# A change to a kernel

A Trainium2 kernel in raw Bass. Each change is traced through the code before it is run; then its result is given, and at the end why.

## The inputs

The reference program's inputs, by name, type and shape:

~~~text
L0_attn_x: float32 [8, 512, 128]
L0_attn_w_q: float32 [128, 1024]
L0_attn_w_kv: float32 [128, 2048]
L0_attn_w_out: float32 [1024, 128]
L0_attn_b_out: float32 [128]
L0_attn_sort_w: float32 [1, 12, 128, 64]
L0_ffn_attn_nw: float32 [128]
L0_ffn_attn_nb: float32 [128]
L0_ffn_wg: float32 [128, 8]
L0_ffn_inter_w: float32 [8, 128, 512]
L0_ffn_inter_b: float32 [8, 512]
L0_ffn_output_w: float32 [8, 512, 128]
L0_ffn_output_b: float32 [8, 128]
L0_ffn_res_inter_w: float32 [128, 512]
L0_ffn_res_inter_b: float32 [512]
L0_ffn_res_output_w: float32 [512, 128]
L0_ffn_res_output_b: float32 [128]
L0_ffn_res_coef: float32 [128, 2]
~~~

## The kernel

This version passes the check below. Parts that the changes do not touch are left out, as marked.

~~~python
from contextlib import ExitStack
import concourse.bass as bass
from concourse import mybir
F32 = mybir.dt.float32
BF16 = mybir.dt.bfloat16
I32 = mybir.dt.int32
ALU = mybir.AluOpType
ACT = mybir.ActivationFunctionType
AX_X = mybir.AxisListType.X
P = 128
TILES = 32
D = 128
DH = 64
# ... lines 14 to 17 left out
W = 8
SEQ = BUCKETS * W
TURNS = 4
TOK = 2 * SEQ
CHUNKS = 4
UNITS = 16
GROUPS = 8
WIN = 10 * W
WIDE = 12 * W
PAD = W + SEQ + 3 * W
EXPERTS = 8
# ... lines 29 to 43 stand in the diff
    nc.vector.tensor_scalar(mean, a, 0.5, None, ALU.mult)
# ... lines 45 to 58 stand in the diff
    steps = []
    for c in chunks:
# ... lines 61 to 84 left out
        if nxt:
            steps += [("own keys", nxt)] + four("kr", nxt)
        if nxt == 3 and following:
# ... lines 88 to 94 stand in the diff
            [("logits", 0), ("logits", 1), ("R",)] + [("q", 0, n) for n in four])
class Banks:
    def __init__(self, steps, base, it=None, per_turn=None):
        self.order = [s for s in steps if s[0] in EMPTIED_BY]
        self.base, self.it, self.per_turn = base, it, per_turn
# ... lines 100 to 106 left out
    def value(self, which, n):
        v = self.base[which] + n
# ... lines 109 to 115 stand in the diff
        return ctx.enter_context(nc.psum_tensor(name, [P, cols], F32))
    def sem(name):
        return ctx.enter_context(nc.semaphore(name))
# ... lines 119 to 140 left out
    ident = sb("ident", P)
# ... lines 142 to 145 left out
    probs = sb("probs", GROUPS * 24)
# ... lines 147 to 154 stand in the diff
    ps_e = psum("ps_e", 1024)
    ps_o = psum("ps_o", 512)
    x_loaded = [sem(f"x_loaded{i}") for i in range(TURNS)]
    w_qkv_loaded = sem("w_qkv_loaded")
    sort_loaded = sem("sort_loaded")
    out_loaded = sem("out_loaded")
# ... lines 161 to 166 stand in the diff
    xt_full = sem("xt_full")
    xt_done = sem("xt_done")
# ... lines 169 to 174 left out
    work_dve = sem("work_dve")
# ... lines 176 to 193 left out
    e_full = sem("e_full")
# ... lines 195 to 202 stand in the diff
    per_turn = Banks(TURN, before_first).count
    def first_banks():
        return Banks(FIRST, before_first)
    def turn_banks(it):
        return Banks(TURN, before_turns, it, per_turn)
    def last_banks():
        return Banks(LAST, {k: before_turns[k] + (TURNS - 1) * per_turn[k] for k in per_turn})
# ... lines 210 to 214 left out
    def bank(banks, job):
        o = banks.nth[job][0] % 2 * 512
        return work[:, o:o + 512]
    block = ctx.enter_context(nc.Block())
    @block.sync
    def _(sp):
# ... lines 221 to 234 left out
        def local_values(banks):
            emptied(sp, banks, ("v", 0, 3))
            for b in range(2):
                for g in range(GROUPS):
                    lo = 1 if g == 0 else 0
                    hi = 9 if g == GROUPS - 1 else 10
# ... lines 241 to 252 stand in the diff
                                 view(v_re, 8 * g, 8, 0, [[256, W], [1, 256]])).then_inc(mixed_loaded, 16)
            if following:
                local_values(banks)
# ... lines 256 to 263 stand in the diff
        def link(ins):
            done[0] += 1
            ins.then_inc(pool_chain, 1)
            pool.wait_ge(pool_chain, done[0])
# ... lines 268 to 273 stand in the diff
        nc.gpsimd.memset(q_diag[:, :], 0.0).then_inc(consts_ready, 1)
# ... lines 275 to 277 left out
        for p0 in (0, 64):
            v = mask_sort[p0:p0 + 64, :].rearrange("p (u t) -> p u t", t=W)
            link(nc.gpsimd.affine_select(out=v, in_=v, compare_op=ALU.is_ge, fill=0.0, base=0,
                                         pattern=[[-8, 8], [0, 8]], channel_multiplier=1))
# ... lines 282 to 292 left out
            link(nc.gpsimd.affine_select(out=last, in_=last, compare_op=ALU.is_ge, fill=OUT_OF_SEQUENCE,
                                         base=55, pattern=[[0, W]], channel_multiplier=-1))
        nc.gpsimd.memset(stat[:, :], 0.0).then_inc(consts_ready, 1)
        pool.wait_ge(out_loaded, 32)
        for i in range(TURNS):
            pool.wait_ge(xn_ready, 2 * i + 2)
            xv = xg[:, PART * i:PART * (i + 1), :]
            nc.gpsimd.tensor_tensor(xv, xv, view(bias_out, 0, P, 0, [[0, PART], [1, D]]), ALU.add).then_inc(x_biased, 1)
        def turn(it, steps, banks):
            for step in steps:
# ... lines 303 to 308 stand in the diff
                    if u:
                        pool.wait_ge(e_full, it * UNITS + u)
                    if u < 4:
                        shape, src, m = (GROUPS, 4, 24), [[24, GROUPS], [0, 4], [1, 24]], (mask_loc, [[0, GROUPS], [24, 4], [1, 24]])
                    else:
                        shape, src, m = (2 * GROUPS, W, W), [[W, 2 * GROUPS], [0, W], [1, W]], (mask_sort, [[0, 2 * GROUPS], [W, W], [1, W]])
                    n = shape[0] * shape[1] * shape[2]
                    nc.gpsimd.tensor_tensor(p_wide[:, 0:n].rearrange("p (a m b) -> p a m b", m=shape[1], b=shape[2]),
                                            view(probs, 0, P, 0, src), view(m[0], 0, P, 0, m[1]),
                                            ALU.mult).then_inc(p_spread, 1)
        with pool.Fori(0, TURNS - 1) as it:
            turn(it, TURN, turn_banks(it))
        turn(TURNS - 1, LAST, last_banks())
    @block.scalar
# ... lines 323 to 329 stand in the diff
            dst = xn_cur[:, n * 512:n * 512 + 512] if n < 2 else xn_t[:, (n - 2) * 512:(n - 1) * 512]
            nc.scalar.copy(dst, work[:, (n % 2) * 512:(n % 2) * 512 + 512]).then_inc(xt_done, 1)
        def turn(it, steps, banks):
            def empty(job, dst, src):
                full(act, banks, job)
                nc.scalar.copy(dst, src).then_inc(work_act, 1)
            for step in steps:
# ... lines 337 to 342 stand in the diff
                    g = step[1]
                    empty(step, feats_t[:, g * 512:g * 512 + 512], bank(banks, step))
                elif kind == "R":
# ... lines 346 to 411 left out
    def _(dve):
        done = [0]
        def link(ins):
            done[0] += 1
            ins.then_inc(dve_chain, 1)
# ... lines 417 to 430 stand in the diff
                                    ALU.add).then_inc(xsum_ready, 1)
        def turn(it, steps, banks):
# ... lines 433 to 438 stand in the diff
            def sort_matrix():
                lw = [bank(banks, ("logits", g))[:, 0:(b - a) * 64].rearrange("p (h v) -> p h v", v=BUCKETS)
# ... lines 441 to 481 left out
            def probabilities(u):
                k = 24 if u < 4 else 16
                sv3 = shifted[:, 0:GROUPS * k].rearrange("p (g k) -> p g k", k=k)
                dve.wait_ge(exped, it * UNITS + (u + 1))
                nc.vector.tensor_reduce(stat[:, GROUPS:2 * GROUPS], sv3, AX_X, ALU.add).then_inc(sum_done, 1)
                dve.wait_ge(sum_done, it * UNITS + (u + 1))
                nc.vector.reciprocal(stat[:, 2 * GROUPS:3 * GROUPS], stat[:, GROUPS:2 * GROUPS]).then_inc(inv_done, 1)
                dve.wait_ge(inv_done, it * UNITS + (u + 1))
                if u:
# ... lines 491 to 499 stand in the diff
                    probabilities(step[1])
                elif step[0] == "own keys":
# ... lines 502 to 504 left out
                elif step[0] == "kr":
                    c, n = step[1:]
                    pp, half = divmod(n, 2)
                    full(dve, banks, step)
                    nc.vector.tensor_copy(view(keys_t, 0, P, pp * 16 * P + 64 + half * 4, [[1, 4], [P, 16], [8, 8]]),
                                          bank(banks, step).rearrange("p (t g u) -> p t g u", t=4, g=16)).then_inc(work_dve, 1)
                elif step[0] == "next x":
                    dve.wait_ge(cur_ready, it + 1)
                    bucket_sums()
# ... lines 514 to 521 stand in the diff
        normalise(1)
        dve.wait_ge(consts_ready, 1)
# ... lines 524 to 532 left out
    def _(pe):
# ... lines 534 to 701 left out
        pe.wait_ge(xt_done, TILES // 4)
        pe.wait_ge(out_loaded, 32)
# ... lines 704 to 710 stand in the diff
        return ctx.enter_context(nc.psum_tensor(name, [P, cols], F32))
    def sem(name):
# ... lines 713 to 725 stand in the diff
    res_w1 = sb("res_w1", INTER)
    res_w2 = sb("res_w2", CH * D)
    w1 = [sb(f"w1_{i}", INTER) for i in range(2)]
    w2 = [sb(f"w2_{i}", CH * D) for i in range(2)]
    b2 = sb("b2", E * D)
    res_b2 = sb("res_b2", D)
    vecs = sb("vecs", D)
    cols = sb("cols", VEC)
    ident = sb("ident_b", P)
    before = sb("before", P, BF16)
    ones = sb("ones", P, BF16)
# ... lines 737 to 744 stand in the diff
    chosen = sb("chosen", TILES * E)
    chosen_bf = sb("chosen_bf", TILES * E, BF16)
    s = {n: sb(n, TILES) for n in ("gmax", "cmax", "gsum", "csum", "top", "first", "slot", "kept", "lost", "share")}
    slot_i = sb("slot_i", TILES, I32)
# ... lines 749 to 755 stand in the diff
    moe = nc.dram_tensor("moe", (TOKENS + SLOTS, D), F32, kind="Internal").ap()
    ps_t = psum("ps_t", 1024)
    ps_h = psum("ps_h", 1024)
    ps_o = psum("ps_o_b", 1024)
    ps_g = psum("ps_g", 512)
    ps_l = psum("ps_l", 512)
    weights_in = sem("weights_in")
    gate_in = sem("gate_in")
    blank_ready = sem("blank_ready")
# ... lines 765 to 770 stand in the diff
    root_ready = sem("root_ready_b")
    y_ready = sem("y_ready")
    base_ready = sem("base_ready")
    rows_ready = sem("rows_ready")
    vecs_full = sem("vecs_full")
    vecs_done = sem("vecs_done")
    t_full = sem("t_full")
    t_done = sem("t_done")
    g_full = sem("g_full")
    shift_ready = sem("shift_ready")
    exp_ready = sem("exp_ready")
    chosen_ready = sem("chosen_ready")
    l_full = sem("l_full")
    slots_ready = sem("slots_ready")
    scattered = sem("scattered")
    h_full = sem("h_full")
    h_done = sem("h_done")
# ... lines 788 to 795 stand in the diff
    moe_in = [sem(f"moe_in{i}") for i in range(4)]
    res_added = sem("res_added")
# ... lines 798 to 806 stand in the diff
    def spread(name, n, off=0):
        return view(s[name], 0, P, off, [[1, TILES], [0, n]])
    block = ctx.enter_context(nc.Block())
    @block.sync
    def _(sp):
# ... lines 812 to 814 left out
        sp.dma_start(vecs[c_nb:c_nb + 1, :], A["attn_nb"].rearrange("(a p) -> a p", a=1)).then_inc(weights_in, 16)
        sp.dma_start(w_gate[:, 0:E], A["wg"]).then_inc(gate_in, 16)
        sp.dma_start(w_gate[:, E:E + 2], A["res_coef"]).then_inc(gate_in, 16)
        sp.dma_start(res_w1[:, :], A["res_inter_w"]).then_inc(gate_in, 16)
        sp.dma_start(res_w2[:, :].rearrange("p (c d) -> p c d", d=D),
# ... lines 820 to 858 stand in the diff
        done = [0]
        def link(ins):
# ... lines 861 to 877 stand in the diff
        nc.gpsimd.iota(counts_i[:, 0:E], pattern=[[-1, E]], base=E, channel_multiplier=0)
        link(nc.gpsimd.iota(counts_i[:, E:2 * E], pattern=[[CAP, E]], base=0, channel_multiplier=0))
# ... lines 880 to 896 stand in the diff
            pool.wait_ge(o_done, BANKS + GRP + 1 + e)
# ... lines 898 to 904 stand in the diff
            act.wait_ge(h_full, base + (c + 1))
            nc.scalar.activation(h_t[i][:, c * 512:c * 512 + 512], ps_h[:, (c % 2) * 512:(c % 2) * 512 + 512], GELU,
                                 bias=bias(c)).then_inc(h_done, 1)
# ... lines 908 to 924 stand in the diff
            for i in range(2):
                gelu_steps(act, turn * (2 * CH) + CH * i, i, lambda c: cols[:, c_rb1 + c:c_rb1 + c + 1])
        with act.Fori(0, E // 2) as turn:
            for i in range(2):
                act.wait_ge(xt_full, turn * 2 + (i + 1))
                nc.scalar.activation(xe_t[i][:, :], ps_t[:, i * 512:i * 512 + 512], ACT.Identity,
                                     scale=cols[:, c_nw:c_nw + 1], bias=cols[:, c_nb:c_nb + 1]).then_inc(xt_done, 1)
# ... lines 932 to 934 left out
    def _(dve):
        done = [0]
        def link(ins):
            done[0] += 1
# ... lines 939 to 957 stand in the diff
        nc.vector.tensor_reduce(s["gmax"][:, :], lg[:, :, 0:E], AX_X, ALU.max)
        link(nc.vector.tensor_reduce(s["cmax"][:, :], lg[:, :, E:E + 2], AX_X, ALU.max))
        nc.vector.tensor_tensor(gt[:, :, 0:E], lg[:, :, 0:E], spread("gmax", E), ALU.subtract)
        nc.vector.tensor_tensor(gt[:, :, E:E + 2], lg[:, :, E:E + 2], spread("cmax", 2), ALU.subtract).then_inc(shift_ready, 1)
# ... lines 962 to 985 left out
        link(nc.vector.tensor_tensor(s["lost"][:, :], s["kept"][:, :], spare[:, :], ALU.mult))
        link(nc.vector.tensor_tensor(s["lost"][:, :], spare[:, :], s["lost"][:, :], ALU.subtract))
        nc.vector.tensor_tensor(slot_i[:, :], s["slot"][:, :], s["lost"][:, :], ALU.add).then_inc(slots_ready, 1)
# ... lines 989 to 995 stand in the diff
                rv = res[i][:, :].rearrange("p (t d) -> p t d", d=D)
                dve.wait_ge(o_full, turn * 2 + (i + 1))
                nc.vector.tensor_tensor(rv, ps_o[:, i * 512:i * 512 + 512].rearrange("p (t d) -> p t d", d=D),
                                        view(res_b2, 0, P, 0, [[0, 4], [1, D]]), ALU.add).then_inc(o_done, 1)
                dve.wait_ge(o_done, turn * 2 + (BANKS + i + 1))
# ... lines 1001 to 1049 stand in the diff
                nc.tensor.matmul(ps_h[:, (c % 2) * 512:(c % 2) * 512 + 512], wa[:, c * P:c * P + P], moving,
                                 start=True, stop=True).then_inc(h_full, 1)
        def outer(base, passes, i, wb):
            pe.wait_ge(h_done, base + (BANKS + CH))
            pe.wait_ge(o_done, passes + 1)
            for j in range(4):
                for c in range(CH):
                    last = nc.tensor.matmul(ps_o[:, i * 512 + j * D:i * 512 + j * D + D],
# ... lines 1058 to 1090 stand in the diff
    from concourse import mybir as _mybir
# ... lines 1092 to 1103 left out
~~~

## The check

Each version is built for the chip and then run in the instruction-level simulator with its race detector on. The run must end, and the outputs must be finite and agree with the reference within bounds. A version can fail by a data race, a semaphore race, a deadlock, NaN or inf, wrong values, a read of memory that it has not written, or a refusal by the build. The simulator fills memory that was never written with NaN and refuses most reads of bytes that still belong to an earlier tile.

## Change 1, to the kernel above

~~~diff
--- before.py
+++ after.py
@@ -29,15 +29,18 @@
 CAP = 512
 INTER = 512
 OUT_OF_SEQUENCE = -1.0e30
+PART = TILES // TURNS
+ROW = D + 4
+BLOCK = PART * ROW
 def view(t, part, nparts, offset, dims):
     row = t.shape[1]
     return bass.AP(tensor=t, offset=part * row + offset, ap=[[row, nparts]] + dims)
-def layer_norm_steps(nc, link, x, stats, small, n, eps, var_ready, wait_root):
+def layer_norm_stats(nc, link, x, stats, small, n, eps, var_ready):
     for t in range(n):
         last = nc.vector.bn_stats(stats[:, 6 * t:6 * t + 6], x(t))
     link(last)
     st = stats[:, 0:6 * n].rearrange("p (t s) -> p s t", s=6)
-    mean, rstd, a, b, v = (small[:, i * TILES:i * TILES + n] for i in range(5))
+    mean, _, a, b, v = (small[:, i * PART:i * PART + n] for i in range(5))
     nc.vector.tensor_tensor(a, st[:, 1, :], st[:, 4, :], ALU.add)
     nc.vector.tensor_tensor(b, st[:, 1, :], st[:, 4, :], ALU.subtract)
     link(nc.vector.tensor_tensor(v, st[:, 2, :], st[:, 5, :], ALU.add))
@@ -45,14 +48,23 @@
     nc.vector.tensor_scalar(v, v, 1.0 / D, eps, ALU.mult, ALU.add)
     link(nc.vector.tensor_tensor(b, b, b, ALU.mult))
     nc.vector.scalar_tensor_tensor(v, b, 0.25, v, ALU.mult, ALU.add).then_inc(var_ready, 1)
-    wait_root()
+def layer_norm_scale(nc, link, small, n):
+    _, rstd, a, b, v = (small[:, i * PART:i * PART + n] for i in range(5))
     link(nc.vector.reciprocal(rstd, a))
     link(nc.vector.tensor_tensor(b, rstd, rstd, ALU.mult))
     link(nc.vector.tensor_tensor(b, b, v, ALU.mult))
     link(nc.vector.tensor_scalar(b, b, -0.5, 1.5, ALU.mult, ALU.add))
     link(nc.vector.tensor_tensor(rstd, rstd, b, ALU.mult))
+def layer_norm_rows(nc, small, out, x, n):
+    for t in range(n):
+        last = nc.vector.tensor_scalar(out(t), x(t), small[:, t:t + 1], small[:, PART + t:PART + t + 1],
+                                       ALU.subtract, ALU.mult)
+    return last
 EMPTIED_BY = {"feats": "act", "v": "act", "k": "act", "rt": "act", "q": "act", "kn": "act", "vr": "act",
               "logits": "dve", "kr": "dve", "out": "dve"}
+NORM_AFTER = {("softmax", 1): ("ffn norm", 0), ("values", 1): ("ffn root", 0), ("softmax", 3): ("ffn norm", 1),
+              ("softmax", 4): ("ffn base", 0), ("softmax", 5): ("ffn base", 1), ("values", 4): ("ffn norm", 2),
+              ("values", 5): ("ffn root", 1), ("softmax", 7): ("ffn norm", 3)}
 def plan(chunks, following):
     def four(name, c):
         return [(name, c, n) for n in range(4)]
@@ -88,7 +100,7 @@
             steps.append(("next x",))
         steps.append(("values", u))
     steps += [("out", CHUNKS - 1, 0), ("out", CHUNKS - 1, 1)]
-    return steps
+    return [s for step in steps for s in (step, NORM_AFTER.get(step)) if s]
 def first_plan():
     four = range(4)
     return ([("v", 0, n) for n in four] + [("root",)] + [("feats", g) for g in range(3)] + [("k", 0, n) for n in four] +
@@ -109,7 +121,7 @@
         return v if self.it is None else self.it * self.per_turn[which] + v
     def total(self):
         return {k: self.base[k] + self.count[k] for k in self.base}
-def attention_block(nc, ctx, x_sb, A):
+def attention_block(nc, ctx, x_sb, base_dram, A):
     def sb(name, cols, dt=F32):
         return ctx.enter_context(nc.sbuf_tensor(name, [P, cols], dt))
     def psum(name, cols):
@@ -147,8 +159,10 @@
     p_wide = sb("p_wide", GROUPS * P)
     stat = sb("stat", 3 * GROUPS)
     rstat = sb("rstat", 3 * 16)
-    bn = sb("bn", 6 * TILES)
-    ln_small = sb("ln_small", 5 * TILES)
+    bn = sb("bn", 6 * PART)
+    ln_small = sb("ln_small", 5 * PART)
+    y_tmp = sb("y_tmp", PART * D)
+    base_tmp = sb("base_tmp", PART // 2 * D)
     xn_nat = vals[1]
     work = psum("work", 1024)
     ps_s = psum("ps_s", 1024)
@@ -161,6 +175,12 @@
     ident_ready = sem("ident_ready")
     consts_ready = sem("consts_ready")
     pool_chain = sem("pool_chain")
+    norm_chain = sem("norm_chain")
+    ffn_var = sem("ffn_var")
+    ffn_root = sem("ffn_root")
+    y_ready = sem("y_ready")
+    base_ready = sem("base_ready")
+    base_stored = sem("base_stored")
     var_ready = sem("var_ready")
     root_ready = sem("root_ready")
     xn_ready = sem("xn_ready")
@@ -195,8 +215,10 @@
     e_done = sem("e_done")
     o_full = sem("o_full")
     o_done = sem("o_done")
-    xg = x_sb[:, :].rearrange("p (t d) -> p t d", d=D)
-    PART = TILES // TURNS
+    xg = x_sb[:, :].rearrange("p (t r) -> p t r", r=ROW)[:, PART:, 0:D]
+    def x_tiles(block, t, n):
+        cols = x_sb[:, bass.ds(block * BLOCK + t * ROW, n * ROW)]
+        return cols.rearrange("p (t r) -> p t r", r=ROW)[:, :, 0:D]
     FIRST, TURN, LAST = first_plan(), plan(range(CHUNKS), True), plan(range(CHUNKS), False)
     before_first = {"full": 0, "act": 0, "dve": 0}
     before_turns = Banks(FIRST, before_first).total()
@@ -241,12 +263,17 @@
                     src = BUCKETS * b + GROUPS * g - 1
                     sp.dma_start(view(vals[0], lo * W, (hi - lo) * W, (b * GROUPS + g) * 256, [[1, 256]]),
                                  view(v_nat, src + lo, hi - lo, 0, [[256, W], [1, 256]])).then_inc(loc_loaded, 16)
-        def turn(banks, following):
+        def turn(it, banks, following):
             for c in range(1, CHUNKS):
                 emptied(sp, banks, ("v", c, 3))
                 for g in range(16):
                     sp.dma_start(view(vals[c % 2], 0, 64, g * 256, [[1, 256]]),
                                  view(v_nat, 8 * g, 8, 0, [[256, W], [1, 256]])).then_inc(own_loaded, 16)
+                if c == 2:
+                    for h in range(2):
+                        sp.wait_ge(base_ready, it * 2 + (h + 1))
+                        sp.dma_start(base_dram[bass.ds(it, 1), :, h * 512:h * 512 + 512].rearrange("a p d -> p (a d)"),
+                                     base_tmp[:, :]).then_inc(base_stored, 16)
                 emptied(sp, banks, ("vr", c, 3))
                 for g in range(16):
                     sp.dma_start(view(vals[c % 2], 64, 64, g * 256, [[1, 256]]),
@@ -256,8 +283,9 @@
         sp.wait_ge(consts_ready, 1)
         local_values(first_banks())
         with sp.Fori(0, TURNS - 1) as it:
-            turn(turn_banks(it), True)
-        turn(last_banks(), False)
+            turn(it, turn_banks(it), True)
+        turn(TURNS - 1, last_banks(), False)
+        sp.wait_ge(base_stored, 32 * TURNS)
     @block.gpsimd
     def _(pool):
         done = [0]
@@ -268,6 +296,10 @@
         link(nc.gpsimd.memset(ident[:, :], 0.0))
         nc.gpsimd.affine_select(out=ident[:, :], in_=ident[:, :], compare_op=ALU.not_equal, fill=1.0,
                                 base=0, pattern=[[-1, P]], channel_multiplier=1).then_inc(ident_ready, 1)
+        nc.gpsimd.memset(x_sb[:, 0:BLOCK], 0.0)
+        link(nc.gpsimd.memset(view(x_sb, 0, P, BLOCK + D, [[ROW, TILES], [1, ROW - D]]), 0.0))
+        nc.gpsimd.iota(view(x_sb, 0, P, BLOCK + D, [[ROW, TILES]]).bitcast(I32), pattern=[[P, TILES]], base=0,
+                       channel_multiplier=1)
         nc.gpsimd.memset(vals[0][:, :], 0.0)
         nc.gpsimd.memset(keys_loc[:, :], 0.0)
         nc.gpsimd.memset(r_blk[:, :], 0.0)
@@ -303,6 +335,14 @@
                 if step[0] == "next x":
                     full(pool, banks, ("q", 3, 3))
                     nc.gpsimd.tensor_copy(xn_cur[:, :], xn_t[:, bass.ds(it * TOK, TOK)]).then_inc(cur_ready, 1)
+                elif step[0] == "ffn base":
+                    h = step[1]
+                    pool.wait_ge(y_ready, it + 1)
+                    if h:
+                        pool.wait_ge(base_stored, it * 32 + 16 * h)
+                    nc.gpsimd.tensor_tensor(base_tmp[:, :].rearrange("p (t d) -> p t d", d=D), x_tiles(it, 4 * h, 4),
+                                            y_tmp[:, h * 512:h * 512 + 512].rearrange("p (t d) -> p t d", d=D),
+                                            ALU.add).then_inc(base_ready, 1)
                 elif step[0] == "softmax":
                     u = step[1]
                     pool.wait_ge(p_ready, it * UNITS + (u + 1))
@@ -323,7 +363,7 @@
     def _(act):
         def root(i):
             act.wait_ge(var_ready, i + 1)
-            nc.scalar.activation(ln_small[:, 2 * TILES:2 * TILES + PART], ln_small[:, 4 * TILES:4 * TILES + PART],
+            nc.scalar.activation(ln_small[:, 2 * PART:3 * PART], ln_small[:, 4 * PART:5 * PART],
                                  ACT.Sqrt).then_inc(root_ready, 1)
         def transposed(n):
             act.wait_ge(xt_full, n + 1)
@@ -337,6 +377,10 @@
                 kind = step[0]
                 if kind == "root":
                     root(1)
+                elif kind == "ffn root":
+                    act.wait_ge(ffn_var, it * 2 + (step[1] + 1))
+                    nc.scalar.activation(ln_small[:, 2 * PART:3 * PART], ln_small[:, 4 * PART:5 * PART],
+                                         ACT.Sqrt).then_inc(ffn_root, 1)
                 elif kind == "feats":
                     if step[1] == 0 and steps is TURN:
                         act.wait_ge(mixed_loaded, it * 768 + 768)
@@ -417,14 +461,13 @@
             dve.wait_ge(dve_chain, done[0])
         def normalise(i):
             dve.wait_ge(x_loaded[i], 16)
-            layer_norm_steps(nc, link, lambda t: xg[:, PART * i + t, :], bn, ln_small, PART, 1e-5,
-                             var_ready, lambda: dve.wait_ge(root_ready, i + 1))
-            for t in range(PART):
-                T = PART * i + t
-                ins = nc.vector.tensor_scalar(xn_nat[:, T * D:T * D + D], xg[:, T, :], ln_small[:, t:t + 1],
-                                              ln_small[:, TILES + t:TILES + t + 1], ALU.subtract, ALU.mult)
-                if t % 4 == 3:
-                    ins.then_inc(xn_ready, 1)
+            layer_norm_stats(nc, link, lambda t: xg[:, PART * i + t, :], bn, ln_small, PART, 1e-5, var_ready)
+            dve.wait_ge(root_ready, i + 1)
+            layer_norm_scale(nc, link, ln_small, PART)
+            for half in range(2):
+                t0 = PART * i + 4 * half
+                layer_norm_rows(nc, ln_small[:, 4 * half:], lambda t: xn_nat[:, (t0 + t) * D:(t0 + t + 1) * D],
+                                lambda t: xg[:, t0 + t, :], 4).then_inc(xn_ready, 1)
             dve.wait_ge(xn_ready, 2 * i + 2)
         def bucket_sums():
             nc.vector.tensor_reduce(xsum_cur[:, :], xn_cur[:, :].rearrange("p (b w) -> p b w", w=W), AX_X,
@@ -433,6 +476,7 @@
             rmax, rsum, rinv = (rstat[:, 16 * k:16 * k + SORT_HEADS] for k in range(3))
             hs = [(0, 8), (8, 12)]
             R_LINKS = 4
+            NORM_LINKS = 2 * (3 + 5) + 1
             def rlink(k, ins):
                 ins.then_inc(r_link, 1)
                 dve.wait_ge(r_link, it * R_LINKS + (R_LINKS + k + 1))
@@ -491,9 +535,35 @@
                     dve.wait_ge(p_spread, it * UNITS + u)
                 nc.vector.tensor_tensor(probs[:, 0:GROUPS * k].rearrange("p (g k) -> p g k", k=k), sv3,
                                         view(stat, 0, P, 2 * GROUPS, [[1, GROUPS], [0, k]]), ALU.mult).then_inc(p_ready, 1)
+            norm_links = [0]
+            def norm_link(ins):
+                norm_links[0] += 1
+                ins.then_inc(norm_chain, 1)
+                dve.wait_ge(norm_chain, it * NORM_LINKS + norm_links[0])
+            def ffn_norm(k):
+                def x(t):
+                    return x_sb[:, bass.ds(it * BLOCK + t * ROW, D)]
+                def y(t):
+                    return y_tmp[:, t * D:t * D + D]
+                if k == 0:
+                    layer_norm_stats(nc, norm_link, x, bn, ln_small, PART, 1e-5, ffn_var)
+                elif k == 1:
+                    dve.wait_ge(ffn_root, it * 2 + 1)
+                    layer_norm_scale(nc, norm_link, ln_small, PART)
+                    layer_norm_rows(nc, ln_small, y, x, PART).then_inc(y_ready, 1)
+                elif k == 2:
+                    dve.wait_ge(y_ready, it + 1)
+                    layer_norm_stats(nc, norm_link, y, bn, ln_small, PART, 1e-12, ffn_var)
+                else:
+                    dve.wait_ge(ffn_root, it * 2 + 2)
+                    layer_norm_scale(nc, norm_link, ln_small, PART)
+                    dve.wait_ge(base_ready, it * 2 + 2)
+                    norm_link(layer_norm_rows(nc, ln_small, x, y, PART))
             for step in steps:
                 if step[0] == "R":
                     sort_matrix()
+                elif step[0] == "ffn norm":
+                    ffn_norm(step[1])
                 elif step[0] == "scores":
                     shifted_scores(step[1])
                 elif step[0] == "softmax":
@@ -514,8 +584,9 @@
                 elif step[0] == "out":
                     n = step[2]
                     full(dve, banks, step)
-                    xs = x_sb[:, bass.ds(it * TOK + n * 512, 512)]
-                    nc.vector.tensor_tensor(xs, xs, bank(banks, step), ALU.add).then_inc(work_dve, 1)
+                    xs = x_tiles(it + 1, 4 * n, 4)
+                    nc.vector.tensor_tensor(xs, xs, bank(banks, step).rearrange("p (t d) -> p t d", d=D),
+                                            ALU.add).then_inc(work_dve, 1)
         normalise(0)
         dve.wait_ge(xt_done, 2)
         bucket_sums()
@@ -704,7 +775,7 @@
         with pe.Fori(0, TURNS - 1) as it:
             turn(it, TURN, turn_banks(it))
         turn(TURNS - 1, LAST, last_banks())
-def feed_forward_block(nc, ctx, x_sb, A, out):
+def feed_forward_block(nc, ctx, x_sb, base_dram, A, out):
     def sb(name, cols, dt=F32):
         return ctx.enter_context(nc.sbuf_tensor(name, [P, cols], dt))
     def psum(name, cols):
@@ -713,13 +784,13 @@
         return ctx.enter_context(nc.semaphore(name))
     E = EXPERTS
     CH = INTER // P
-    ROW = D + 4
     SLOTS = E * CAP
     TOKENS = TILES * P
     GRP = TOKENS // 512
     VEC = E * CH + CH + 2
-    y = sb("y", TOKENS)
-    rows = sb("rows", TILES * ROW)
+    acc = sb("acc", TOKENS)
+    moe_sb = sb("moe_sb", TOKENS)
+    y = sb("y", PART * D)
     a_t = sb("a_t", TOKENS)
     blank = sb("blank", SLOTS // P * ROW)
     w_gate = sb("w_gate", E + 2)
@@ -737,8 +808,8 @@
     rank = sb("rank", E)
     first_slot = sb("first_slot", E)
     spare = sb("spare", TILES)
-    bn = sb("bn_b", 6 * TILES)
-    ln_small = sb("ln_small_b", 5 * TILES)
+    bn = sb("bn_b", 6 * PART)
+    ln_small = sb("ln_small_b", 5 * PART)
     gates = sb("gates", TILES * (E + 2))
     work1 = sb("work1", TILES * E)
     work2 = sb("work2", TILES * E)
@@ -749,7 +820,8 @@
     counts_i = sb("counts_i", 2 * E, I32)
     h_t = [sb(f"h_t{i}", CH * 512) for i in range(2)]
     res = [sb(f"res{i}", 512) for i in range(2)]
-    xe = [sb(f"xe{i}", CAP // P * ROW) for i in range(2)]
+    xe_all = sb("xe_all", E * CAP // P * ROW)
+    xe = [sb(f"xe{i}", CAP) for i in range(2)]
     xe_t = [sb(f"xe_t{i}", CAP) for i in range(2)]
     eo = [sb(f"eo{i}", 512) for i in range(2)]
     disp = nc.dram_tensor("disp", (SLOTS + TOKENS, ROW), F32, kind="Internal").ap()
@@ -765,6 +837,7 @@
     disp_blank = sem("disp_blank")
     moe_blank = sem("moe_blank")
     consts_ready = sem("consts_ready_b")
+    ident_ready = sem("ident_ready_b")
     pool_chain = sem("pool_chain_b")
     dve_chain = sem("dve_chain_b")
     var_ready = sem("var_ready_b")
@@ -788,8 +861,11 @@
     o_full = sem("o_full_b")
     o_done = sem("o_done_b")
     res_link = sem("res_link")
-    xe_loaded = [sem(f"xe_loaded{i}") for i in range(2)]
-    we_loaded = [sem(f"we_loaded{i}") for i in range(2)]
+    base_in = sem("base_in")
+    xe_loaded = [sem(f"xe_loaded{i}") for i in range(E)]
+    w1_loaded = [sem(f"w1_loaded{i}") for i in range(2)]
+    w2_loaded = [sem(f"w2_loaded{i}") for i in range(2)]
+    xe_ready = sem("xe_ready")
     xt_full = sem("xt_full_b")
     xt_done = sem("xt_done_b")
     sent = [sem(f"sent{i}") for i in range(2)]
@@ -798,9 +874,11 @@
     BANKS = 2
     fin = sem("fin")
     stored = sem("stored")
-    xg = x_sb[:, :].rearrange("p (t d) -> p t d", d=D)
+    rg = x_sb[:, :].rearrange("p (t r) -> p t r", r=ROW)[:, PART:, :]
+    x1g = rg[:, TILES - PART:, 0:D]
     yg = y[:, :].rearrange("p (t d) -> p t d", d=D)
-    rg = rows[:, :].rearrange("p (t r) -> p t r", r=ROW)
+    ag = acc[:, :].rearrange("p (t d) -> p t d", d=D)
+    mg = moe_sb[:, :].rearrange("p (t d) -> p t d", d=D)
     gt = gates[:, :].rearrange("p (t e) -> p t e", e=E + 2)
     c_b1, c_rb1, c_nw, c_nb = 0, E * CH, E * CH + CH, E * CH + CH + 1
     GELU = ACT.Gelu_apprx_tanh
@@ -820,39 +898,42 @@
                      A["res_output_w"].rearrange("(c p) d -> p c d", p=P)).then_inc(gate_in, 16)
         sp.dma_start(res_b2[:, :], A["res_output_b"].rearrange("(a d) -> a d", a=1).to_broadcast([P, D])).then_inc(gate_in, 16)
         sp.dma_start(b2[:, :], A["output_b"].rearrange("(a e) d -> a (e d)", a=1).to_broadcast([P, E * D])).then_inc(gate_in, 16)
-        sp.wait_ge(blank_ready, 2)
+        sp.wait_ge(blank_ready, 1)
         sp.dma_start(disp[0:SLOTS, :].rearrange("(e p j) r -> p e (j r)", e=E, p=P),
                      blank[:, :].rearrange("p (e r) -> p e r", e=E)).then_inc(disp_blank, 16)
         sp.dma_start(moe[0:TOKENS, :].rearrange("(t p) d -> p t d", p=P),
                      view(blank, 0, P, 0, [[ROW, TILES], [1, D]])).then_inc(moe_blank, 16)
-        def load_weights(e, i):
-            sp.dma_start(w1[i][:, :], A["inter_w"][bass.ds(e, 1), :, :].rearrange("a p n -> (a p) n")).then_inc(we_loaded[i], 16)
+        sp.dma_start(acc[:, 0:(TURNS - 1) * TOK].rearrange("p (a d) -> p a d", d=TOK),
+                     base_dram[1:TURNS].rearrange("a p d -> p a d")).then_inc(base_in, 16)
+        def load_w1(e, i):
+            sp.dma_start(w1[i][:, :], A["inter_w"][bass.ds(e, 1), :, :].rearrange("a p n -> (a p) n")).then_inc(w1_loaded[i], 16)
+        def load_w2(e, i):
             sp.dma_start(w2[i][:, :].rearrange("p (c d) -> p c d", d=D),
-                         A["output_w"][bass.ds(e, 1), :, :].rearrange("a (c p) d -> p (a c) d", p=P)).then_inc(we_loaded[i], 16)
-        def load_rows(e, i):
-            sp.dma_start(xe[i][:, :], disp[bass.ds(e * CAP, CAP), :].rearrange("(p j) r -> p (j r)", p=P)).then_inc(xe_loaded[i], 16)
+                         A["output_w"][bass.ds(e, 1), :, :].rearrange("a (c p) d -> p (a c) d", p=P)).then_inc(w2_loaded[i], 16)
         for i in range(2):
-            load_weights(i, i)
+            load_w1(i, i)
+            load_w2(i, i)
         sp.wait_ge(scattered, 16 * TILES)
-        for i in range(2):
-            load_rows(i, i)
+        for e in range(E):
+            sp.dma_start(xe_all[:, e * CAP // P * ROW:(e + 1) * CAP // P * ROW],
+                         disp[e * CAP:(e + 1) * CAP, :].rearrange("(p j) r -> p (j r)", p=P)).then_inc(xe_loaded[e], 16)
         with sp.Fori(0, E // 2 - 1) as turn:
             for i in range(2):
+                sp.wait_ge(h_full, turn * (2 * CH) + (GRP * CH + CH * (i + 1)))
+                load_w1(turn * 2 + (2 + i), i)
                 sp.wait_ge(o_full, turn * 2 + (GRP + 1 + i))
-                load_weights(turn * 2 + (2 + i), i)
-                sp.wait_ge(sent[i], turn * 64 + 64)
-                load_rows(turn * 2 + (2 + i), i)
+                load_w2(turn * 2 + (2 + i), i)
         for i in range(2):
             sp.wait_ge(sent[i], 64 * (E // 2))
         for i in range(4):
             t = TILES // 4
-            sp.dma_start(yg[:, t * i:t * i + t, :],
+            sp.dma_start(mg[:, t * i:t * i + t, :],
                          moe[t * P * i:t * P * (i + 1), :].rearrange("(t p) d -> p t d", p=P)).then_inc(moe_in[i], 16)
         for i in range(4):
             t = TILES // 4
             sp.wait_ge(fin, i + 1)
             sp.dma_start(out.rearrange("b (t p) d -> p (b t) d", p=P)[:, t * i:t * i + t, :],
-                         xg[:, t * i:t * i + t, :]).then_inc(stored, 16)
+                         ag[:, t * i:t * i + t, :]).then_inc(stored, 16)
         sp.wait_ge(stored, 64)
     @block.gpsimd
     def _(pool):
@@ -861,17 +942,14 @@
             done[0] += 1
             ins.then_inc(pool_chain, 1)
             pool.wait_ge(pool_chain, done[0])
-        nc.gpsimd.memset(blank[:, :], 0.0)
-        nc.gpsimd.memset(rows[:, :], 0.0)
         nc.gpsimd.memset(before[:, :], 1.0)
         nc.gpsimd.memset(ones[:, :], 1.0)
         link(nc.gpsimd.memset(ident[:, :], 0.0))
+        nc.gpsimd.affine_select(out=ident[:, :], in_=ident[:, :], compare_op=ALU.not_equal, fill=1.0, base=0,
+                                pattern=[[-1, P]], channel_multiplier=1).then_inc(ident_ready, 1)
+        link(nc.gpsimd.memset(blank[:, :], 0.0))
         nc.gpsimd.iota(view(blank, 0, P, D, [[ROW * 4, E], [ROW, 4]]).bitcast(I32),
                        pattern=[[CAP, E], [1, 4]], base=TOKENS, channel_multiplier=4).then_inc(blank_ready, 1)
-        nc.gpsimd.iota(view(rows, 0, P, D, [[ROW, TILES]]).bitcast(I32), pattern=[[P, TILES]], base=0,
-                       channel_multiplier=1).then_inc(blank_ready, 1)
-        nc.gpsimd.affine_select(out=ident[:, :], in_=ident[:, :], compare_op=ALU.not_equal, fill=1.0, base=0,
-                                pattern=[[-1, P]], channel_multiplier=1)
         nc.gpsimd.affine_select(out=before[:, :], in_=before[:, :], compare_op=ALU.is_gt, fill=0.0, base=0,
                                 pattern=[[1, P]], channel_multiplier=-1)
         nc.gpsimd.iota(slot_i[:, :], pattern=[[P, TILES]], base=SLOTS, channel_multiplier=1)
@@ -880,17 +958,12 @@
         nc.gpsimd.tensor_copy(spare[:, :], slot_i[:, :])
         nc.gpsimd.tensor_copy(rank[:, :], counts_i[:, 0:E])
         nc.gpsimd.tensor_copy(first_slot[:, :], counts_i[:, E:2 * E]).then_inc(consts_ready, 1)
-        for i in range(4):
-            t = TILES // 4
-            pool.wait_ge(y_ready, 1)
-            nc.gpsimd.tensor_tensor(xg[:, t * i:t * i + t, :], xg[:, t * i:t * i + t, :], yg[:, t * i:t * i + t, :],
-                                    ALU.add).then_inc(base_ready, 1)
         pool.wait_ge(slots_ready, 1)
         pool.wait_ge(disp_blank, 16)
-        pool.wait_ge(rows_ready, TILES)
+        pool.wait_ge(rows_ready, 1)
         for t in range(TILES):
             nc.gpsimd.indirect_dma_start(out=disp[:, :], out_offset=bass.IndirectOffsetOnAxis(ap=slot_i[:, t:t + 1], axis=0),
-                                         in_=rows[:, t * ROW:t * ROW + ROW], in_offset=None).then_inc(scattered, 16)
+                                         in_=rg[:, t, :], in_offset=None).then_inc(scattered, 16)
         pool.wait_ge(moe_blank, 16)
         for e in range(E):
             i = e % 2
@@ -898,7 +971,7 @@
             for j in range(4):
                 nc.gpsimd.indirect_dma_start(
                     out=moe[:, :],
-                    out_offset=bass.IndirectOffsetOnAxis(ap=view(xe[i], 0, P, j * ROW + D, [[1, 1]]).bitcast(I32), axis=0),
+                    out_offset=bass.IndirectOffsetOnAxis(ap=view(xe_all, 0, P, (4 * e + j) * ROW + D, [[1, 1]]).bitcast(I32), axis=0),
                     in_=eo[i][:, j * D:j * D + D], in_offset=None).then_inc(sent[i], 16)
     def gelu_steps(act, base, i, bias):
         for c in range(CH):
@@ -908,17 +981,23 @@
     @block.scalar
     def _(act):
         act.sem_inc(h_done, BANKS)
+        def columns(groups):
+            for n in groups:
+                act.wait_ge(t_full, n + 1)
+                nc.scalar.activation(a_t[:, n * 512:n * 512 + 512], ps_t[:, (n % 2) * 512:(n % 2) * 512 + 512],
+                                     ACT.Identity, scale=cols[:, c_nw:c_nw + 1],
+                                     bias=cols[:, c_nb:c_nb + 1]).then_inc(t_done, 1)
         for n in range(2):
             act.wait_ge(var_ready, n + 1)
-            nc.scalar.activation(ln_small[:, 2 * TILES:3 * TILES], ln_small[:, 4 * TILES:5 * TILES],
+            nc.scalar.activation(ln_small[:, 2 * PART:3 * PART], ln_small[:, 4 * PART:5 * PART],
                                  ACT.Sqrt).then_inc(root_ready, 1)
-        act.wait_ge(vecs_full, 1)
-        nc.scalar.copy(cols[:, :], ps_l[:, 0:VEC]).then_inc(vecs_done, 1)
-        act.wait_ge(vecs_done, 1)
-        for n in range(GRP):
-            act.wait_ge(t_full, n + 1)
-            nc.scalar.activation(a_t[:, n * 512:n * 512 + 512], ps_t[:, (n % 2) * 512:(n % 2) * 512 + 512], ACT.Identity,
-                                 scale=cols[:, c_nw:c_nw + 1], bias=cols[:, c_nb:c_nb + 1]).then_inc(t_done, 1)
+            if n == 0:
+                act.wait_ge(vecs_full, 1)
+                nc.scalar.copy(cols[:, :], ps_l[:, 0:VEC]).then_inc(vecs_done, 1)
+                act.wait_ge(vecs_done, 1)
+                columns(range(0, 2))
+            else:
+                columns(range(2, GRP))
         act.wait_ge(shift_ready, 1)
         nc.scalar.activation(gates[:, :], gates[:, :], ACT.Exp).then_inc(exp_ready, 1)
         with act.Fori(0, GRP // 2) as turn:
@@ -939,19 +1018,16 @@
             ins.then_inc(dve_chain, 1)
             dve.wait_ge(dve_chain, done[0])
         dve.sem_inc(o_done, BANKS)
-        layer_norm_steps(nc, link, lambda t: xg[:, t, :], bn, ln_small, TILES, 1e-5, var_ready,
-                         lambda: dve.wait_ge(root_ready, 1))
-        for t in range(TILES):
-            ins = nc.vector.tensor_scalar(yg[:, t, :], xg[:, t, :], ln_small[:, t:t + 1],
-                                          ln_small[:, TILES + t:TILES + t + 1], ALU.subtract, ALU.mult)
-        ins.then_inc(y_ready, 1)
-        dve.wait_ge(y_ready, 1)
-        layer_norm_steps(nc, link, lambda t: yg[:, t, :], bn, ln_small, TILES, 1e-12, var_ready,
-                         lambda: dve.wait_ge(root_ready, 2))
-        dve.wait_ge(blank_ready, 2)
-        for t in range(TILES):
-            nc.vector.tensor_scalar(rg[:, t, 0:D], yg[:, t, :], ln_small[:, t:t + 1],
-                                    ln_small[:, TILES + t:TILES + t + 1], ALU.subtract, ALU.mult).then_inc(rows_ready, 1)
+        layer_norm_stats(nc, link, lambda t: x1g[:, t, :], bn, ln_small, PART, 1e-5, var_ready)
+        dve.wait_ge(root_ready, 1)
+        layer_norm_scale(nc, link, ln_small, PART)
+        link(layer_norm_rows(nc, ln_small, lambda t: yg[:, t, :], lambda t: x1g[:, t, :], PART))
+        layer_norm_stats(nc, link, lambda t: yg[:, t, :], bn, ln_small, PART, 1e-12, var_ready)
+        nc.vector.tensor_tensor(ag[:, TILES - PART:, :], x1g, yg, ALU.add).then_inc(base_ready, 1)
+        dve.wait_ge(root_ready, 2)
+        layer_norm_scale(nc, link, ln_small, PART)
+        dve.wait_ge(base_ready, 1)
+        layer_norm_rows(nc, ln_small, lambda t: x1g[:, t, :], lambda t: yg[:, t, :], PART).then_inc(rows_ready, 1)
         dve.wait_ge(consts_ready, 1)
         dve.wait_ge(g_full, 1)
         lg = ps_g[:, 0:TILES * (E + 2)].rearrange("p (t e) -> p t e", e=E + 2)
@@ -989,7 +1065,7 @@
         link(nc.vector.tensor_tensor(s["share"][:, :], s["top"][:, :], s["kept"][:, :], ALU.mult))
         link(nc.vector.tensor_tensor(s["share"][:, :], s["share"][:, :], gt[:, :, E + 1], ALU.mult))
         link(nc.vector.tensor_copy(s["csum"][:, :], gt[:, :, E]))
-        dve.wait_ge(base_ready, 4)
+        dve.wait_ge(base_in, 16)
         dve.wait_ge(gate_in, 96)
         with dve.Fori(0, GRP // 2) as turn:
             for i in range(2):
@@ -1001,49 +1077,63 @@
                 c0 = s["csum"][:, bass.ds(turn * 8 + 4 * i, 4)].unsqueeze(2).to_broadcast([P, 4, D])
                 nc.vector.tensor_tensor(rv, rv, c0, ALU.mult).then_inc(res_link, 1)
                 dve.wait_ge(res_link, turn * 2 + (i + 1))
-                xs = x_sb[:, bass.ds(turn * 1024 + 512 * i, 512)]
+                xs = acc[:, bass.ds(turn * 1024 + 512 * i, 512)]
                 nc.vector.tensor_tensor(xs, xs, res[i][:, :], ALU.add).then_inc(res_added, 1)
-        with dve.Fori(0, E // 2) as turn:
+        def stage(e, i):
+            src = xe_all[:, bass.ds(e * (CAP // P * ROW), CAP // P * ROW)].rearrange("p (j r) -> p j r", r=ROW)
+            nc.vector.tensor_copy(xe[i][:, :].rearrange("p (j d) -> p j d", d=D), src[:, :, 0:D]).then_inc(xe_ready, 1)
+        def add_bias(turn, i):
+            dve.wait_ge(o_full, turn * 2 + (GRP + 1 + i))
+            be = b2[:, bass.ds(turn * (2 * D) + i * D, D)].unsqueeze(1).to_broadcast([P, 4, D])
+            nc.vector.tensor_tensor(eo[i][:, :].rearrange("p (t d) -> p t d", d=D),
+                                    ps_o[:, i * 512:i * 512 + 512].rearrange("p (t d) -> p t d", d=D),
+                                    be, ALU.add).then_inc(o_done, 1)
+        for e in range(E):
+            dve.wait_ge(xe_loaded[e], 16)
+            if e < 2:
+                stage(e, e)
+        with dve.Fori(0, E // 2 - 1) as turn:
             for i in range(2):
-                dve.wait_ge(o_full, turn * 2 + (GRP + 1 + i))
-                be = b2[:, bass.ds(turn * (2 * D) + i * D, D)].unsqueeze(1).to_broadcast([P, 4, D])
-                nc.vector.tensor_tensor(eo[i][:, :].rearrange("p (t d) -> p t d", d=D),
-                                        ps_o[:, i * 512:i * 512 + 512].rearrange("p (t d) -> p t d", d=D),
-                                        be, ALU.add).then_inc(o_done, 1)
+                dve.wait_ge(xt_full, turn * 2 + (i + 1))
+                stage(turn * 2 + (2 + i), i)
+                add_bias(turn, i)
+                dve.wait_ge(sent[i], turn * 64 + 64)
+        for i in range(2):
+            add_bias(E // 2 - 1, i)
         dve.wait_ge(res_added, GRP)
         for i in range(4):
             dve.wait_ge(moe_in[i], 16)
             for t in range(TILES // 4 * i, TILES // 4 * (i + 1)):
-                ins = nc.vector.scalar_tensor_tensor(xg[:, t, :], yg[:, t, :], s["share"][:, t:t + 1], xg[:, t, :],
+                ins = nc.vector.scalar_tensor_tensor(ag[:, t, :], mg[:, t, :], s["share"][:, t:t + 1], ag[:, t, :],
                                                      ALU.mult, ALU.add)
             ins.then_inc(fin, 1)
     @block.tensor
     def _(pe):
-        pe.wait_ge(consts_ready, 1)
+        def columns(groups):
+            for n in groups:
+                if n >= 2:
+                    pe.wait_ge(t_done, n - 1)
+                for t in range(4):
+                    T = 4 * n + t
+                    last = nc.tensor.transpose(ps_t[:, (n % 2) * 512 + t * P:(n % 2) * 512 + t * P + P], rg[:, T, 0:D],
+                                               ident[:, :])
+                last.then_inc(t_full, 1)
+        def gate_logits(groups):
+            for n in groups:
+                pe.wait_ge(t_done, n + 1)
+                for T in range(4 * n, 4 * n + 4):
+                    last = nc.tensor.matmul(ps_g[:, T * (E + 2):(T + 1) * (E + 2)], a_t[:, T * P:T * P + P],
+                                            w_gate[:, :], start=True, stop=True)
+            return last
+        pe.wait_ge(ident_ready, 1)
         pe.wait_ge(weights_in, 64)
         nc.tensor.transpose(ps_l[:, 0:VEC], vecs[0:VEC, :], ident[0:VEC, 0:VEC]).then_inc(vecs_full, 1)
+        columns(range(6))
         pe.wait_ge(gate_in, 96)
-        for n in range(GRP):
-            pe.wait_ge(rows_ready, 4 * n + 4)
-            if n >= 2:
-                pe.wait_ge(t_done, n - 1)
-            for t in range(4):
-                T = 4 * n + t
-                last = nc.tensor.transpose(ps_t[:, (n % 2) * 512 + t * P:(n % 2) * 512 + t * P + P], rg[:, T, 0:D],
-                                           ident[:, :])
-            last.then_inc(t_full, 1)
-        for n in range(GRP):
-            pe.wait_ge(t_done, n + 1)
-            for T in range(4 * n, 4 * n + 4):
-                last = nc.tensor.matmul(ps_g[:, T * (E + 2):(T + 1) * (E + 2)], a_t[:, T * P:T * P + P], w_gate[:, :],
-                                        start=True, stop=True)
-        last.then_inc(g_full, 1)
-        pe.wait_ge(chosen_ready, 1)
-        nc.tensor.matmul(ps_l[:, 64:64 + TILES * E], before[:, :], chosen_bf[:, :], start=True, stop=False)
-        for k in range(1, TILES):
-            last = nc.tensor.matmul(ps_l[:, 64 + k * E:64 + TILES * E], ones[:, :], chosen_bf[:, 0:(TILES - k) * E],
-                                    start=False, stop=(k == TILES - 1))
-        last.then_inc(l_full, 1)
+        gate_logits(range(6))
+        pe.wait_ge(rows_ready, 1)
+        columns(range(6, 8))
+        gate_logits(range(6, 8)).then_inc(g_full, 1)
         def inner(base, wa, moving):
             for c in range(CH):
                 pe.wait_ge(h_done, base + (c + 1))
@@ -1058,33 +1148,59 @@
                                             h_t[i][:, c * 512 + j * P:c * 512 + j * P + P],
                                             wb[:, c * D:c * D + D], start=(c == 0), stop=(c == CH - 1))
             last.then_inc(o_full, 1)
-        with pe.Fori(0, GRP // 2) as turn:
-            for i in range(2):
-                base = turn * (2 * CH) + CH * i
-                inner(base, res_w1, a_t[:, bass.ds(turn * 1024 + 512 * i, 512)])
-                outer(base, turn * 2 + i, i, res_w2)
-        with pe.Fori(0, E // 2) as turn:
-            for i in range(2):
-                base = turn * (2 * CH) + (GRP * CH + CH * i)
-                pe.wait_ge(xe_loaded[i], turn * 16 + 16)
-                for j in range(4):
-                    last = nc.tensor.transpose(ps_t[:, i * 512 + j * P:i * 512 + j * P + P],
-                                               xe[i][:, j * ROW:j * ROW + D], ident[:, :])
-                last.then_inc(xt_full, 1)
-                pe.wait_ge(we_loaded[i], turn * 32 + 32)
-                pe.wait_ge(xt_done, turn * 2 + (i + 1))
-                inner(base, w1[i], xe_t[i][:, :])
-                outer(base, turn * 2 + (GRP + i), i, w2[i])
+        def res_inner(turn, i):
+            inner(turn * (2 * CH) + CH * i, res_w1, a_t[:, bass.ds(turn * 1024 + 512 * i, 512)])
+        def res_outer(turn, i):
+            outer(turn * (2 * CH) + CH * i, turn * 2 + i, i, res_w2)
+        def expert_inner(turn, i):
+            pe.wait_ge(w1_loaded[i], turn * 16 + 16)
+            pe.wait_ge(xe_ready, turn * 2 + (i + 1))
+            for j in range(4):
+                last = nc.tensor.transpose(ps_t[:, i * 512 + j * P:i * 512 + j * P + P], xe[i][:, j * D:j * D + D],
+                                           ident[:, :])
+            last.then_inc(xt_full, 1)
+            pe.wait_ge(xt_done, turn * 2 + (i + 1))
+            inner(turn * (2 * CH) + (GRP * CH + CH * i), w1[i], xe_t[i][:, :])
+        def expert_outer(turn, i):
+            pe.wait_ge(w2_loaded[i], turn * 16 + 16)
+            outer(turn * (2 * CH) + (GRP * CH + CH * i), turn * 2 + (GRP + i), i, w2[i])
+        res_inner(0, 0)
+        pe.wait_ge(chosen_ready, 1)
+        nc.tensor.matmul(ps_l[:, 64:64 + TILES * E], before[:, :], chosen_bf[:, :], start=True, stop=False)
+        for k in range(1, TILES):
+            last = nc.tensor.matmul(ps_l[:, 64 + k * E:64 + TILES * E], ones[:, :], chosen_bf[:, 0:(TILES - k) * E],
+                                    start=False, stop=(k == TILES - 1))
+        last.then_inc(l_full, 1)
+        with pe.Fori(0, GRP // 2 - 1) as turn:
+            res_inner(turn, 1)
+            res_outer(turn, 0)
+            res_inner(turn + 1, 0)
+            res_outer(turn, 1)
+        last_turn = GRP // 2 - 1
+        res_inner(last_turn, 1)
+        res_outer(last_turn, 0)
+        res_outer(last_turn, 1)
+        expert_inner(0, 0)
+        with pe.Fori(0, E // 2 - 1) as turn:
+            expert_inner(turn, 1)
+            expert_outer(turn, 0)
+            expert_inner(turn + 1, 0)
+            expert_outer(turn, 1)
+        last_turn = E // 2 - 1
+        expert_inner(last_turn, 1)
+        expert_outer(last_turn, 0)
+        expert_outer(last_turn, 1)
 _INS = ['x', 'w_q', 'w_kv', 'w_out', 'b_out', 'sort_w']
 _FFN = ['attn_nw', 'attn_nb', 'wg', 'inter_w', 'inter_b', 'output_w', 'output_b', 'res_inter_w', 'res_inter_b',
         'res_output_w', 'res_output_b', 'res_coef']
 def program(nc, A, out):
     with ExitStack() as outer:
-        x_sb = outer.enter_context(nc.sbuf_tensor("x_sb", [P, TILES * D], F32))
+        x_sb = outer.enter_context(nc.sbuf_tensor("x_sb", [P, (TURNS + 1) * BLOCK], F32))
+        base_dram = nc.dram_tensor("base", (TURNS, P, PART * D), F32, kind="Internal").ap()
         with ExitStack() as ctx:
-            attention_block(nc, ctx, x_sb, A)
+            attention_block(nc, ctx, x_sb, base_dram, A)
         with ExitStack() as ctx:
-            feed_forward_block(nc, ctx, x_sb, A, out)
+            feed_forward_block(nc, ctx, x_sb, base_dram, A, out)
 def kernel(**inputs):
     import numpy as _np
     import concourse.bacc as _bacc
~~~

### Trace

**1. Hunks in order.**
- PART=8, ROW=132 and BLOCK=1056 become globals. The layer norm is split into stats, scale and rows, and its scratch strides by PART.
- NORM_AFTER puts "ffn norm/root/base" steps into the plan.
- Attention adds y_tmp, base_tmp and the sems norm_chain, ffn_var, ffn_root, y_ready, base_ready and base_stored. x_sb is reached by blocks.
- SP stores base_tmp to base_dram twice per turn.
- Pool zeroes block 0, writes index columns and does "ffn base". Act does "ffn root". DVE does ffn_norm(0..3) and "out" into block it+1.
- Feed forward: rows is replaced by x_sb, and acc, moe_sb and xe_all are new. Weight sems are split, PE work is software-pipelined, and DVE stages xe.
- x_sb grows to 5·1056 columns.

**2. Layout of x_sb.** The row is 5280 columns. The index view starts at 1056+128 and ends at 1056+31·132+131 = 5279, in range. `xg` drops the first 8 rows, so blocks 1..4 hold x. In turn `it` the norm handles block `it`, and "out" writes block `it`+1. Turn 0 normalises the zero block: variance 1e-5, then 1e-12, so the roots are non-zero and no inf appears. Who writes block 0 first? The Pool memset does, ahead of the `q_diag` memset that increments `consts_ready`. DVE has `dve.wait_ge(consts_ready, 1)` before its turns.

**3. Split layer norm.** Slots of 8 columns: mean 0, rstd 1, a 2, b 3, v 4. Act reads 4·PART:5·PART and writes 2·PART:3·PART, matching v and a. In `normalise`, half 1 passes `ln_small[:, 4:]`; rstd is then at 4+8+t, which is right. The scratch is reused by ffn_norm only after both of the early roots were waited for.

**4. norm_chain count.** Stats has three links (bn, v, b squared) and scale has five. Two of each plus the last link of part 3 give 17, and `NORM_LINKS` is 2·8+1 = 17. In turn 1 the first wait is for 18, so the count agrees.

**5. Handshake in a turn.** Part 0 increments ffn_var to 2it+1, act's root 0 brings ffn_root to 2it+1, and part 1 waits for that and increments y_ready. Part 2 brings ffn_var to 2it+2, and part 3 waits ffn_root 2it+2 and base_ready 2it+2 before it overwrites x. Could y_tmp be overwritten while Pool still reads it? Its next write is part 1 of the following turn, behind part 3's `dve.wait_ge(base_ready, it * 2 + 2)` on DVE.

**6. base_tmp, first turn.** It holds 4·128 = 512 columns and is used for both halves.
- it=0, h=0: Pool writes, base_ready=1. SP waits 1 and issues store 0.
- h=1: Pool waits base_stored 16, so store 0 has read its bytes. Pool writes, base_ready=2. SP issues store 1, which will bring base_stored to 32.

**7. base_tmp, middle trip.** At it=1, h=0, Pool waits `y_ready` 2, then meets `if h:` with h=0. It skips the base_stored wait and writes base_tmp, all 512 columns. What orders this write after store 1 of turn 0 has read the same 512 columns? The needed value would be base_stored ≥ 32.

Other waits on base_stored: Pool's h=1 wait (it·32+16), which comes later, and SP's final `sp.wait_ge(base_stored, 32 * TURNS)`. DVE's base_ready wait orders Pool's additions, not the store. y_ready 2 comes from DVE, which never waits on base_stored.

**8. Could a later DMA on SP's queue close it?** Pool may learn, through DVE and PE, that later `vr` and `loc_loaded` loads finished. The Trainium skill's DMA page says completion is not FIFO per issuing engine; only within one queue of one SDMA engine does a later descriptor's completion show that earlier reads are finished. The store has 128 partitions outermost on both sides, so k=16. The printed later `vr` loads have 64 against 8 outermost, so k=8 and half of the store's engines are not covered. The local loads have 9 or 10 source buckets outermost, so they use fewer than 16 as well. No printed wait names the store's semaphore, so the order is not established. The same holds at it=2 and it=3.

**9. SP wait placement.** At c=2 SP waits base_ready 2it+1 and 2it+2, which follow softmax 4 and 5. Part 3 after softmax 7 needs both. It would hang if `("v", 2, 3)` came after softmax 7; the lines of `plan` that place it are left out. Its `vr` loads for chunk 2 are delayed, not needed by chunk 1.

**10. Feed forward, acc and x.** base_dram[1:4] fills acc columns 0..3071; DVE writes `ag[:, 24:]`, columns 3072 up, disjoint. SP's final wait for 128 precedes the load. PE transposes tiles 0..23 (normalised in turns 1..3) before `rows_ready`, and tiles 24..31 after it.

**11. PE pipeline.** h_full reaches 32 after the residuals, and w1's wait turn·8+32+4(i+1) follows the inner matmuls that read that buffer. w2 waits on o_full. Act writes h_t[0] for the next inner only after h_full from matmuls issued behind outer(turn,0). DVE's stage waits xt_full turn·2+i+1 before overwriting xe[i]; at turn 0, i=0 it stages expert 2 and raises xe_ready to 3, which expert_inner(1,0) wants. The last trip, turn 2, stages experts 6 and 7. eo[i] is guarded by sent[i].

**12. Act and PE order.** Act's columns 0..1 need only ident and cols; the second root needs DVE, which needs only root 1. No cycle there. Gate logits wait t_done 8 before expert_inner(0,0) reuses ps_t.

**13. Names and space.** `y_ready` and `base_ready` are now used in both blocks, where other repeated names carry `_b`; the first block's context closes before the second opens. The Trainium skill does not say whether a repeat is refused. The attention space total cannot be formed from printed lines.

**14. Weighing.** The finding is step 7: Pool's first-half write in turns 1..3 against the previous turn's second store, both on base_tmp, with no semaphore between. In time the store should finish long before, so values would probably be right, but a detector that follows semaphores should report it in the second turn. The repeated names are only a remote refusal risk. The forecast is a data race on base_tmp.

Verdict before the run: it fails with a data race (chance of passing: 24 in 100).

### Result

The version failed with a data race.

~~~text
RaceCondition: Single-core race (core 0)
WRITE(base_tmp) without proper synchronization with prior op READ(base_tmp) that updates base_stored to 32, but this WRITE only waited on base_stored >= 16. The prior op is SDMA packets on HWDGE queue of SP (qSPDynamicHW) engines 0,1,2,3,4,5,6,7,8,9,10,11,12,13,14,15 (#74 on engine 0).
Prior Instruction I-160 :  SP DMACopy out=[dt.float32@base_set:R[SP_tmp_158][[1024, 128], [1, 512]], R64[SP_bcreg1_lo:SP_bcreg1_hi]] in=[dt.float32@base_tmp_set:[[512, 128], [1, 512]], R64[SP_bcreg1_lo:SP_bcreg1_hi]] queue=qSPDynamicHW mode=Copy oob_is_err=True cce_op=AluOpType.bypass single_packet=False ant_dge_precooked=True  update:S[base_stored]+=16
Current Instruction I-441 :  PL TensorTensor out=[dt.float32@base_tmp_set:[[512, 128], [1, 512]]] in=[dt.float32@x_sb_set:R[Pool_tmp_446][[5280, 128], [132, 4], [1, 128]], dt.float32@y_tmp_set:[[1024, 128], [1, 512]]] op=AluOpType.add  update:S[base_ready]++1
~~~

## Trying a fix

Step 7 found this fault. The message's READ is SP's second store of turn 0, which brings `base_stored` to 32; its WRITE is Pool's h=0 addition in turn 1. The guard `if h:` hides that wait, leaving only the earlier >= 16. The repair must supply `it * 32` at h=0.

~~~diff
--- before.py
+++ after.py
@@ -339,6 +339,5 @@
                     h = step[1]
                     pool.wait_ge(y_ready, it + 1)
-                    if h:
-                        pool.wait_ge(base_stored, it * 32 + 16 * h)
+                    pool.wait_ge(base_stored, it * 32 + 16 * h)
                     nc.gpsimd.tensor_tensor(base_tmp[:, :].rearrange("p (t d) -> p t d", d=D), x_tiles(it, 4 * h, 4),
                                             y_tmp[:, h * 512:h * 512 + 512].rearrange("p (t d) -> p t d", d=D),
~~~

At h=0 Pool now waits for 0, 32, 64 and 96, so each earlier store has read `base_tmp` before it is overwritten. Those stores were released by additions of the previous turn, so no new cycle appears, and each later increment follows the wait. No space is added. The remaining risk is a fault that the early stop hid: left-out lines, the rest of the turns, or the largely rewritten feed-forward block. A pass is more likely than not. Chance of passing: 77 in 100.

The patched version passed the check.

The run confirms that the unconditional wait gives a race-free order in the simulator; the patched version was not run on a chip. It cures the fault and keeps the change whole. It gives up only the overlap of Pool's first-half write with the previous turn's second store, and the wait for 0 in the first turn holds nothing back. The hidden faults that the forecast feared did not show.

## Why change 1 failed

A staging buffer may be rewritten by an engine only after the DMA's reads of it are known to be finished. The message reports that this order was missing. By the Trainium skill's DMA page, the full increment shows completion, while a later DMA shows that the reads are finished only on the rings that both DMAs use. Before the change Pool added in place in `x_sb`, so no store read a staging buffer of that sum. On a chip the store has most of a turn to finish, so harm is possible but improbable.

The trace in hindsight. The forecast was right, and step 7 decided it. Steps 3 and 8 each hold a false statement, and neither bears on the forecast. Step 3 says "both of the early roots", but Pool's waits on `xn_ready` run to 2·`TURNS` and each `normalise` adds 2, so there are four normalisations, each with its own wait on `root_ready`. Step 8's "No printed wait names the store's semaphore" is too wide: step 7 itself lists two waits on `base_stored`, though neither orders this write. Step 8's remark on k for later loads was a side argument; the message confirms the store's 16 engines and shows that the checker found no order for this pair. The pass of the patched version settles the doubts of steps 9 and 13 for the build and the simulator: no hang at SP's wait, and no refusal of the repeated `y_ready` and `base_ready`. Step 9 rested on left-out lines of `plan`. Step 14's guess that the failing version's values would be right was not tested.

To carry over. When a change reuses one staging buffer within a loop turn and across turns, check the first write of the second turn against the last DMA read of the first: a wait skipped for the first half leaves the loop-carried reuse unordered unless something else orders it.
